# Transformer block with SSM, attention, expert mixture, depooling and quantised feed-forward

A Trainium2 kernel in raw Bass, and a series of changes to it. Each change is traced through the code, then its result is given.

The kernel runs its layers as a sequence of functions, each opening one or more `nc.Block`s in which the engines run separate programs ordered by semaphores. `normalise` writes the transposed activations `k.nT` as a high and a low part, and the projections multiply them with split weights on TensorE, accumulating in `k.ps`. For attention, a `Heads` object holds `Q` and `K` in float16 with `NSLOT` = 4 batch slots and `V` in float32. `self_project` writes projected rows to DRAM in a loop of `NB` = 4 blocks and fills the constant parts of the buffers. `attention` then loads one batch at a time into a slot, adds the negated maximum as row `shift` of `Q`, and pipelines scores, exponentials and outputs over 8 batches.

## The inputs

The reference program's inputs, by name, type and shape:

~~~text
x: float32 [8, 256, 256]
ctx_2048: float32 [8, 256, 512]
mask_BxS2_fk1: float32 [8, 256]
mask_BxS2_if0: int32 [8, 256]
L0_attn_W_alpha_w: float32 [256, 256]
L0_attn_W_alpha_b: float32 [256]
L0_attn_W_B_w: float32 [256, 256]
L0_attn_W_B_b: float32 [256]
L0_attn_W_C_w: float32 [256, 256]
L0_attn_W_C_b: float32 [256]
L0_attn_D_param: float32 [256]
L0_attn_ln_w: float32 [256]
L0_attn_ln_b: float32 [256]
L0_xattn_W_src: float32 [512, 512]
L0_xattn_b_src: float32 [512]
L0_xattn_W_tgt: float32 [256, 256]
L0_xattn_b_tgt: float32 [256]
L0_xattn_W_out: float32 [256, 512]
L0_xattn_b_out: float32 [256]
L0_ffn_Wg: float32 [256, 8]
L0_ffn_W1: float32 [8, 256, 352]
L0_ffn_W2: float32 [8, 256, 352]
L0_ffn_W3: float32 [8, 352, 256]
L0_ffn_Ws1: float32 [256, 704]
L0_ffn_Ws2: float32 [256, 704]
L0_ffn_Ws3: float32 [704, 256]
L1_attn_W_query: float32 [16, 256, 16]
L1_attn_W_key: float32 [16, 256, 16]
L1_attn_W_val: float32 [16, 256, 16]
L1_attn_W_out: float32 [16, 16, 256]
L1_xattn_W_in: float32 [256, 256]
L1_xattn_b_in: float32 [256]
L1_xattn_g_res: float32 [256]
L1_xattn_g_init: float32 [512]
L1_ffn_clip_x: float32 [1]
L1_ffn_clip_down: float32 [1]
L1_ffn_w_gate: float32 [704, 256]
L1_ffn_w_up: float32 [704, 256]
L1_ffn_w_down: float32 [256, 704]
~~~

## The kernel

This version passes the check below. Parts that the changes do not touch are left out, as marked.

~~~python
from contextlib import ExitStack
import numpy as np
import concourse.bass as bass
from concourse import mybir
F32, F16, BF16, I32 = mybir.dt.float32, mybir.dt.float16, mybir.dt.bfloat16, mybir.dt.int32
ALU = mybir.AluOpType
ACT = mybir.ActivationFunctionType
AX = mybir.AxisListType.X
ds = bass.ds
P = 128
B, S, D, CD = 8, 256, 256, 512
T = B * S
NT = T // P
BLK = 512
NB = T // BLK
TB = BLK // P
KD, KC = D // P, CD // P
E, H = 8, 352
EA = E + 2
HCH = [(0, 128), (128, 128), (256, 96)]
NHC = len(HCH)
HS = 2 * H
QCH = [(0, 128), (128, 128), (256, 128), (384, 128), (512, 96), (608, 96)]
EPS = 1e-5
WS = 64.0
NEG = -60000.0
QMAX = 127.0
MAGIC = 1.5 * 2.0 ** 23
SW = {}
# ... lines 30 to 33 left out
NSW = sum(k * m for _, k, m in SW.values())
NEW = 2 * KD * H + NHC * D
V_LNW, V_LNB, V_BA, V_BB, V_BTGT, V_BSRC, V_GRES = 0, 2, 4, 6, 8, 10, 12
R_BC, R_D, R_BV, R_BO, R_BIN, R_GI = range(6)
LOGP = np.float32(-0.001)
DT = float(-np.log(-np.expm1(LOGP)))
# ... lines 40 to 47 left out
def peeled(eng, n, step):
    step(0)
    with eng.Fori(1, n) as i:
        step(i)
PASSES = ((0, 0), (0, 1), (1, 0))
def prepare(nc, k, a):
    with ExitStack() as ctx:
        stage = ctx.enter_context(nc.sbuf_tensor("stage", [P, NSW], F32))
        x_in = ctx.enter_context(nc.semaphore("x_in"))
        w_in = [ctx.enter_context(nc.semaphore(f"w_in{i}")) for i in range(8)]
        high = ctx.enter_context(nc.semaphore("w_high"))
        low = ctx.enter_context(nc.semaphore("w_low"))
        made = ctx.enter_context(nc.semaphore("const_made"))
# ... lines 61 to 64 left out
        def _(sp):
            for lo, hi, piece_in in zip(cuts, cuts[1:], w_in):
                sp.dma_start(stage[:, lo:hi], a["sw"][:, lo:hi]).then_inc(piece_in, 16)
            sp.dma_start(k.X[:], a["x"].rearrange("(n p) d -> p n d", p=P)).then_inc(x_in, 16)
            sp.dma_start(k.vec[:], a["vec"]).then_inc(x_in, 16)
            for r in range(6):
                sp.dma_start(k.rows[:, r, :], a["rows"][r:r + 1, :].to_broadcast([P, D])).then_inc(x_in, 16)
            sp.wait_ge(x_in, 16 * 8)
        @block.scalar
        def _(act):
            for i, (lo, hi) in enumerate(zip(cuts, cuts[1:])):
                act.wait_ge(w_in[i], 16)
                nc.scalar.activation(k.sw[0][:, lo:hi], stage[:, lo:hi], ACT.Copy, scale=WS).then_inc(high, 1)
        @block.vector
        def _(dve):
            nc.vector.memset(k.ones[:], 1.0)
            nc.vector.memset(k.ones16[:], 1.0)
            for i, (lo, hi) in enumerate(zip(cuts, cuts[1:])):
                dve.wait_ge(high, i + 1)
                nc.vector.scalar_tensor_tensor(k.sw[1][:, lo:hi], stage[:, lo:hi], WS, k.sw[0][:, lo:hi],
                                               ALU.mult, ALU.subtract).then_inc(low, 1)
        @block.gpsimd
        def _(pool):
            nc.gpsimd.memset(k.ident[:], 0.0).then_inc(made, 1)
            nc.gpsimd.memset(k.half[:], -0.5).then_inc(made, 1)
            pool.wait_ge(made, 1)
            nc.gpsimd.affine_select(out=k.ident[:], in_=k.ident[:], compare_op=ALU.not_equal, fill=1.0,
                                    base=0, pattern=[[-1, P]], channel_multiplier=1).then_inc(made, 1)
            pool.wait_ge(made, 3)
            nc.gpsimd.tensor_copy(k.identb[:], k.ident[:]).then_inc(made, 1)
def layer_stats(nc, k, tag, ctx, second):
    sem = lambda n: ctx.enter_context(nc.semaphore(f"{tag}_{n}"))
# ... lines 97 to 121 left out
def normalise(nc, k, tag, second=False, w=None, b=None):
    with ExitStack() as ctx:
        sem = lambda n: ctx.enter_context(nc.semaphore(f"{tag}_{n}"))
        xn = ctx.enter_context(nc.sbuf_tensor(f"{tag}_xn", [P, NT, D], F32))
        full = ctx.enter_context(nc.sbuf_tensor(f"{tag}_full", [P, 2, KD, BLK], F32))
# ... lines 127 to 130 left out
        def _(dve):
            dve_stats(dve)
            dve.wait_ge(k.s_fac, 1)
            with dve.Fori(0, NT) as t:
                nc.vector.tensor_scalar(xn[:, ds(t, 1), :], k.X[:, ds(t, 1), :], k.mv[:, ds(t, 1), 0],
                                        k.fac[:, ds(t, 1)], ALU.subtract, ALU.mult).then_inc(s_xn, 1)
            for i in range(NB):
                dve.wait_ge(s_high, i + 1)
                nc.vector.tensor_tensor(k.nT[1][:, :, i * BLK:(i + 1) * BLK], full[:, i % 2],
                                        k.nT[0][:, :, i * BLK:(i + 1) * BLK], ALU.subtract).then_inc(s_low, 1)
        @block.gpsimd
        def _(pool):
            pool_stats(pool)
        @block.tensor
        def _(pe):
            for i in range(NB):
                if i >= 2:
                    pe.wait_ge(s_full, KD * (i - 1))
                pe.wait_ge(s_xn, TB * (i + 1))
                for c in range(KD):
                    for j in range(TB):
                        t = nc.tensor.transpose(k.ps[:, 2 * (i % 2) + c, j * P:(j + 1) * P],
                                                xn[:, i * TB + j, c * P:(c + 1) * P], k.ident[:])
                    t.then_inc(s_turned, 1)
        @block.scalar
        def _(act):
            for i in range(NB):
                if i >= 2:
                    act.wait_ge(s_low, i - 1)
                for c in range(KD):
                    act.wait_ge(s_turned, KD * i + c + 1)
                    nc.scalar.activation(full[:, i % 2, c, :], k.ps[:, 2 * (i % 2) + c, :], ACT.Identity,
                                         scale=1.0 if w is None else k.vec[:, w + c:w + c + 1],
                                         bias=0.0 if b is None else k.vec[:, b + c:b + c + 1]).then_inc(s_full, 1)
                act.wait_ge(s_full, KD * (i + 1))
                nc.scalar.activation(k.nT[0][:, :, i * BLK:(i + 1) * BLK], full[:, i % 2], ACT.Copy).then_inc(s_high, 1)
def ssm(nc, k):
    with ExitStack() as ctx:
        sb = lambda n, s, d=F32: ctx.enter_context(nc.sbuf_tensor("ssm_" + n, s, d))
        sem = lambda n: ctx.enter_context(nc.semaphore("ssm_" + n))
# ... lines 171 to 176 left out
        AU = (("a", V_BA, ACT.Sigmoid, alpha), ("b", V_BB, ACT.Identity, u))
        @block.tensor
        def _(pe):
# ... lines 180 to 192 left out
            def y(i):
                pe.wait_ge(s_low, i + 1)
                wait(pe, s_x, TB * i)
                for j in range(TB):
# ... lines 197 to 211 left out
        def _(act):
            with act.Fori(0, NB) as i:
                for m, (_, bias, fn, dst) in enumerate(AU):
                    for c in range(KD):
                        act.wait_ge(s_au, 4 * i + 2 * m + c + 1)
                        nc.scalar.activation(dst[:, c, ds(i * BLK, BLK)], k.ps[:, 2 * m + c, :], fn,
                                             scale=1.0 / WS, bias=k.vec[:, bias + c:bias + c + 1]).then_inc(s_evac, 1)
        @block.gpsimd
        def _(pool):
            with pool.Fori(0, NB) as i:
                cols = ds(i * BLK, BLK)
                pool.wait_ge(s_scan, 4 * i + 4)
                nc.gpsimd.tensor_copy(h_split[0][:, :, cols], h[:, :, cols]).then_inc(s_high, 1)
                pool.wait_ge(s_high, i + 1)
                nc.gpsimd.tensor_tensor(h_split[1][:, :, cols], h[:, :, cols], h_split[0][:, :, cols],
                                        ALU.subtract).then_inc(s_low, 1)
        @block.vector
        def _(dve):
# ... lines 230 to 236 left out
            def residual(i):
                for j in range(TB):
# ... lines 239 to 242 left out
                    dve.wait_ge(s_res, 4 * n + 1)
                    nc.vector.tensor_tensor(res[:, 1, :], res[:, 0, :], k.rows[:, R_D, :], ALU.mult).then_inc(s_res, 1)
                    dve.wait_ge(s_res, 4 * n + 2)
                    nc.vector.tensor_tensor(res[:, 0, :], res[:, 1, :], k.X[:, ds(n, 1), :], ALU.add).then_inc(s_res, 1)
                    dve.wait_ge(s_res, 4 * n + 3)
                    nc.vector.tensor_tensor(res[:, 1, :], res[:, 0, :], k.rows[:, R_BC, :], ALU.add).then_inc(s_res, 1)
                    dve.wait_ge(s_res, 4 * n + 4)
                    dve.wait_ge(s_y, n + 1)
# ... lines 251 to 263 left out
def cross_project(nc, k, a, A):
    with ExitStack() as ctx:
        sb = lambda n, s, d=F32: ctx.enter_context(nc.sbuf_tensor("xp_" + n, s, d))
        sem = lambda n: ctx.enter_context(nc.semaphore("xp_" + n))
# ... lines 268 to 282 left out
        UNITS = (("tgt", 0, V_BTGT), ("tgt", 1, V_BTGT + 1), ("src", 0, V_BSRC), ("src", 1, V_BSRC + 1))
# ... lines 284 to 297 left out
        def _(pe):
            def two_blocks(ii):
                for s in range(2):
                    i = 2 * ii + s
                    for m, (name, c, _) in enumerate(UNITS):
# ... lines 303 to 305 left out
                        for kc in range(KD if name == "tgt" else KC):
                            src = (lambda p: k.nT[p][:, kc, ds(i * BLK, BLK)]) if name == "tgt" else \
                                  (lambda p: (ctx_h, ctx_l)[p][:, s, kc, :])
                            mm = three_pass(nc, k.ps[:, m % 2, :], lambda p: weight(k, name, kc, p)[:, c * P:(c + 1) * P],
                                            src, kc == 0, kc == (KD if name == "tgt" else KC) - 1)
                        mm.then_inc(s_qk, 1)
                    for j in range(TB):
                        wait(pe, s_vt, TB * i + j - 1)
                        for kc in range(KC):
                            mm = three_pass(nc, k.ps[:, 2 + j % 2, 0:D], lambda p: (ctx_h, ctx_l)[p][:, s, kc, j * P:(j + 1) * P],
                                            lambda p: weight(k, "src", kc, p)[:, D:2 * D], kc == 0, kc == KC - 1)
                        mm.then_inc(s_v, 1)
                        wait(pe, s_x, TB * i + j - 1)
                        for kc in range(KD):
# ... lines 320 to 324 left out
        def _(act):
            for i in range(NB):
                act.wait_ge(s_ctx[i % 2], 16 * (i // 2 + 1))
                if i >= 2:
                    act.wait_ge(s_v, TB * (i - 1))
                nc.scalar.activation(ctx_h[:, i % 2], ctx_in[:, i % 2], ACT.Copy).then_inc(s_ch, 1)
                for m, (_, _, v) in enumerate(UNITS):
                    n = 4 * i + m
                    act.wait_ge(s_qk, n + 1)
                    if n >= 2:
                        act.wait_ge(s_masked, n - 1)
# ... lines 336 to 338 left out
                    if n >= 4:
                        act.wait_ge(s_out[m], 32 * i)
                    nc.scalar.activation(qk_h[:, m, :], masked[:, n % 2, :], ACT.Copy).then_inc(s_high, 1)
                for m in range(4):
                    act.wait_ge(s_low, 4 * i + m + 1)
                    for p, part in enumerate((qk_h, qk_l)):
                        act.dma_start(A.rows_of(k.xqk, m, p)[:, :, i * BLK:(i + 1) * BLK], part[:, m, :]).then_inc(s_out[m], 16)
# ... lines 346 to 348 left out
        def _(dve):
# ... lines 350 to 353 left out
            for i in range(NB):
                for m in range(4):
                    n = 4 * i + m
                    dve.wait_ge(s_biased, n + 1)
                    if n >= 2:
                        dve.wait_ge(s_low, n - 1)
                    nc.vector.tensor_tensor(masked[:, n % 2, :], biased[:, n % 2, :], mask_row[:, i * BLK:(i + 1) * BLK],
                                            ALU.mult).then_inc(s_masked, 1)
                for j in range(TB):
                    n = TB * i + j
                    dve.wait_ge(s_v, n + 1)
                    if n >= 2:
                        dve.wait_ge(s_vm, n - 1)
                    nc.vector.scalar_tensor_tensor(vtmp[:, n % 2, :], k.ps[:, 2 + j % 2, 0:D], 1.0 / WS, k.rows[:, R_BV, :],
                                                   ALU.mult, ALU.add).then_inc(s_vt, 1)
                    dve.wait_ge(s_xb, n + 1)
                    dve.wait_ge(s_o, n + 1)
                    nc.vector.scalar_tensor_tensor(k.X[:, n, :], k.ps[:, 4 + j % 2, 0:D], 1.0 / WS, k.X[:, n, :],
                                                   ALU.mult, ALU.add).then_inc(s_x, 1)
        @block.gpsimd
        def _(pool):
            A.fill(nc, pool, s_fill)
            for i in range(NB):
                pool.wait_ge(s_ch, i + 1)
                nc.gpsimd.tensor_tensor(ctx_l[:, i % 2], ctx_in[:, i % 2], ctx_h[:, i % 2], ALU.subtract).then_inc(s_cl, 1)
                for j in range(TB):
                    n = TB * i + j
                    nc.gpsimd.tensor_tensor(k.X[:, n, :], k.X[:, n, :], k.rows[:, R_BO, :], ALU.add).then_inc(s_xb, 1)
                for m in range(4):
                    n = 4 * i + m
                    pool.wait_ge(s_high, n + 1)
                    nc.gpsimd.tensor_tensor(qk_l[:, m, :], masked[:, n % 2, :], qk_h[:, m, :], ALU.subtract).then_inc(s_low, 1)
                for j in range(TB):
                    n = TB * i + j
                    pool.wait_ge(s_vt, n + 1)
                    nc.gpsimd.tensor_scalar(k.V[:, n, :], vtmp[:, n % 2, :], k.mask_col[:, n:n + 1], None, ALU.mult).then_inc(s_vm, 1)
class Heads:
    def __init__(self, nc, k, ctx, tag, heads, dim, masked):
        sb = lambda n, s, d=F32: ctx.enter_context(nc.sbuf_tensor(tag + n, s, d))
        self.tag, self.heads, self.dim, self.masked = tag, heads, dim, masked
        self.top = 96 if masked else 64
        self.shift = self.top + 1
        self.groups = heads // 4
        self.units = 2 * self.groups
        self.wide = S if dim < 32 else 2 * S
        self.Q, self.K = sb("Q", [P, NSLOT * heads, S], F16), sb("K", [P, NSLOT * heads, S], F16)
        self.V = sb("Vb", [P, 2, 2, heads * 32])
    def rows_of(self, qk, m, part):
        n = P // self.dim
        return qk[m // 2, (m % 2) * n:(m % 2 + 1) * n, part * self.dim:(part + 1) * self.dim, :]
    def fill(self, nc, pool, filled):
        fills = ([(self.Q[96:P, :, :], 1.0), (self.K[96:P, :, :], 1.0)] if self.masked else
                 [(self.Q[:], 0.0), (self.K[0:64, :, :], 0.0), (self.K[64:P, :, :], 1.0)])
        if self.dim < 32:
            fills.append((self.V[:], 1.0))
        for n, (where, value) in enumerate(fills):
            nc.gpsimd.memset(where, value).then_inc(filled, 1)
            pool.wait_ge(filled, n + 1)
NSLOT = 4
def has(b, before=0, after=0):
    return not isinstance(b, int) or (b >= before and b + after < B)
def over_batches(eng, step):
    step(0, 0)
    step(1, 1)
    with eng.Fori(1, B // 2 - 1) as i:
        step(2 * i, 0)
        step(2 * i + 1, 1)
    step(B - 2, 0)
    step(B - 1, 1)
def attention(nc, k, A, qk, wname, wk0, negmask):
    tag, heads, dim, top, shift = A.tag, A.heads, A.dim, A.top, A.shift
    Q, K, V, G, UN = A.Q, A.K, A.V, A.groups, A.units
    MU = 2 * UN
    HALF = UN // 2
    NC = G * S
    scale = float(dim) ** -0.5
    loads = 5 if negmask is not None else 4
    den_row = 0 if dim == 32 else dim
    with ExitStack() as ctx:
        sb = lambda n, s, d=F32: ctx.enter_context(nc.sbuf_tensor(tag + n, s, d))
        sem = lambda n: ctx.enter_context(nc.semaphore(tag + n))
        pT = sb("pT", [P, 2, 4 * S])
        nmx = sb("nmx", [P, 2, 2, heads])
        nmT = sb("nmT", [heads, 2, S], F16)
        sums = sb("sums", [P, 2, A.wide // S, NC])
        den, rec = sb("den", [P, heads * S // P]), sb("rec", [P, heads * S // P])
        rec_d = nc.dram_tensor(tag + "rec_d", (4, NC), F32, kind="Internal").ap()
        recb = sb("recb", [P, NC])
        o = sb("o", [P, NC])
        oh, ol = sb("oh", [P, NC], F16), sb("ol", [P, NC], F16)
        s_load, s_nmin = [sem("load0"), sem("load1")], [sem("nmin0"), sem("nmin1")]
        s_v, s_mx, s_red, s_turn, s_nmT = (sem(n) for n in ("v", "mx", "red", "turn", "nmT"))
        s_st, s_exp, s_pv, s_sum, s_rec, s_o, s_oh, s_ol, s_out, s_x = (sem(n) for n in ("st", "exp", "pv", "sum", "rec", "o", "oh", "ol", "out", "x"))
        s_den, s_recw, s_recr = (sem(n) for n in ("den", "recw", "recr"))
        block = ctx.enter_context(nc.Block())
        @block.sync
        def _(sp):
            def load(b, s):
                sl = (b % NSLOT) * heads
                cols = b * S
                if not isinstance(b, int):
                    sl, cols = sp.snap(sl), sp.snap(cols)
                wait(sp, s_pv, UN * (b - NSLOT + 1))
                for dst, row, src, lo, hi in ((Q, 0, 0, 0, 2), (Q, 2 * dim, 0, 0, 1), (K, 0, 1, 0, 1), (K, dim, 1, 0, 2)):
                    sp.dma_start(dst[row:row + (hi - lo) * dim, ds(sl, heads), :],
                                 qk[src, :, lo * dim:hi * dim, ds(cols, S)].rearrange("h r t -> r h t")).then_inc(s_load[s], 16)
                if negmask is not None:
                    sp.dma_start(K[top:top + 1, ds(sl, heads), :],
                                 negmask[ds(b, 1), :].rearrange("o (h s) -> o h s", h=1).to_broadcast([1, heads, S])).then_inc(s_load[s], 16)
            def maxima(b, s):
                sl = (b % NSLOT) * heads
                if not isinstance(b, int):
                    sl = sp.snap(sl)
                sp.wait_ge(s_nmT, b + 1)
                sp.dma_start(Q[shift:shift + 1, ds(sl, heads), :], nmT[:, s, :]).then_inc(s_nmin[s], 16)
            def gather(b, s):
                sp.wait_ge(s_sum, G * b + G)
# ... lines 471 to 493 left out
        def _(pool):
            def values(b, s):
                wait(pool, s_pv, UN * (b - 1))
                nc.gpsimd.tensor_copy(V[:, s].rearrange("p c (h d) -> p c h d", d=32)[:, :, :, 0:dim],
                                      k.V[:, ds(2 * b, 2), :].rearrange("p c (h d) -> p c h d", d=dim)).then_inc(s_v, 1)
            def low(b):
                pool.wait_ge(s_oh, b + 1)
                nc.gpsimd.tensor_tensor(ol[:], o[:], oh[:], ALU.subtract).then_inc(s_ol, 1)
            def step(b, s):
                if has(b, after=1):
                    values(b + 1, 1 - s)
                if has(b, before=2):
                    low(b - 2)
            values(0, 0)
            over_batches(pool, step)
            low(B - 2)
            low(B - 1)
        @block.tensor
        def _(pe):
# ... lines 513 to 552 left out
            def output(b, part):
                if part == 0:
                    pe.wait_ge(s_ol, b + 1)
                    pe.wait_ge(s_nmT, min(b + 4, B) if isinstance(b, int) else b + 4)
                for piece in (2 * part, 2 * part + 1):
                    tc, g = piece // G, piece % G
# ... lines 559 to 563 left out
            def step(b, s):
                pe.wait_ge(s_nmin[s], 8 * b + 16 - 8 * s)
                pe.wait_ge(s_v, b + 1)
                sl, sl1, sl2 = slot_of(b, 0), slot_of(b + 1, 1), slot_of(b + 2, 2)
                scores(b, sl, 0)
# ... lines 569 to 589 left out
            for m in range(UN):
                max_unit(1, heads, m)
            over_batches(pe, step)
            for b in (B - 2, B - 1):
# ... lines 594 to 598 left out
        def _(act):
            def turned(b, s):
                act.wait_ge(s_turn, b + 1)
                if has(b, before=2):
                    act.wait_ge(s_nmin[s], 8 * b - 8 * s)
                nc.scalar.activation(nmT[:, s, :], k.ps[0:heads, 7, 0:S], ACT.Copy).then_inc(s_nmT, 1)
            def high(b):
                act.wait_ge(s_o, b + 1)
                wait(act, s_out, b)
                nc.scalar.activation(oh[:], o[:], ACT.Copy).then_inc(s_oh, 1)
            def step(b, s):
                for u in range(UN):
# ... lines 611 to 616 left out
                    if u == 1 and has(b, before=2):
                        high(b - 2)
            turned(0, 0)
            over_batches(act, step)
            high(B - 2)
            high(B - 1)
        @block.vector
        def _(dve):
            def reduce(b, s, m):
                tc, hp = m // (heads // 2), m % (heads // 2)
                dve.wait_ge(s_mx, MU * b + m + 1)
                if m == 0 and has(b, before=2):
# ... lines 629 to 644 left out
                nc.vector.tensor_tensor(o[:], sums[:, s, 0, :], recb[:], ALU.mult).then_inc(s_o, 1)
            def residual(b):
                dve.wait_ge(s_out, b + 1)
                nc.vector.scalar_tensor_tensor(k.X[:, ds(2 * b, 2), :], k.ps[:, 7, :].rearrange("p (c d) -> p c d", c=2),
                                               1.0 / WS, k.X[:, ds(2 * b, 2), :], ALU.mult, ALU.add).then_inc(s_x, 1)
            def step(b, s):
                for u in range(UN):
                    if u < HALF and has(b, after=1):
                        for e in range(2):
                            reduce(b + 1, 1 - s, UN + 2 * u + e)
                    if u >= HALF and has(b, after=2):
                        for e in range(2):
                            reduce(b + 2, s, 2 * (u - HALF) + e)
                    if u == UN - 1 and has(b, before=2):
                        residual(b - 2)
                    if u % 2 == 1:
                        collect(b, s, u // 2)
                    if u == 0 and has(b, before=2):
                        divide(b - 2, s)
                    if u == HALF and has(b, before=1):
                        invert(b - 1)
            for m in range(MU):
                reduce(0, 0, m)
            for m in range(UN):
                reduce(1, 1, m)
            over_batches(dve, step)
            divide(B - 2, 0)
            invert(B - 1)
            residual(B - 2)
            divide(B - 1, 1)
            residual(B - 1)
def self_project(nc, k, A):
    with ExitStack() as ctx:
        sem = lambda n: ctx.enter_context(nc.semaphore("mp_" + n))
        qk_h = ctx.enter_context(nc.sbuf_tensor("mp_qk_h", [P, 4, BLK], F16))
        qk_l = ctx.enter_context(nc.sbuf_tensor("mp_qk_l", [P, 4, BLK], F16))
        s_qk, s_high, s_low, s_v, s_vout, s_fill = sem("qk"), sem("high"), sem("low"), sem("v"), sem("vout"), sem("fill")
        s_out = [sem(f"out{m}") for m in range(4)]
        block = ctx.enter_context(nc.Block())
        @block.tensor
        def _(pe):
            def one_block(i):
                for m, (name, c) in enumerate((("q", 0), ("q", 1), ("k", 0), ("k", 1))):
                    wait(pe, s_low, 4 * i)
                    for kc in range(KD):
                        mm = three_pass(nc, k.ps[:, m, :], lambda p: weight(k, name, kc, p)[:, c * P:(c + 1) * P],
                                        lambda p: k.nT[p][:, kc, ds(i * BLK, BLK)], kc == 0, kc == KD - 1)
                    mm.then_inc(s_qk, 1)
                for j in range(TB):
                    wait(pe, s_vout, TB * i)
                    for kc in range(KD):
                        mm = three_pass(nc, k.ps[:, 4 + j, 0:D], lambda p: k.nT[p][:, kc, ds(i * BLK + j * P, P)],
                                        lambda p: weight(k, "v", kc, p), kc == 0, kc == KD - 1)
                    mm.then_inc(s_v, 1)
            peeled(pe, NB, one_block)
        @block.scalar
        def _(act):
            def one_block(i):
                for m in range(4):
                    act.wait_ge(s_qk, 4 * i + m + 1)
                    wait(act, s_out[m], 32 * i)
                    nc.scalar.activation(qk_h[:, m, :], k.ps[:, m, :], ACT.Copy, scale=1.0 / WS).then_inc(s_high, 1)
                for j in range(TB):
                    act.wait_ge(s_v, TB * i + j + 1)
                    nc.scalar.activation(k.V[:, ds(i * TB + j, 1), :], k.ps[:, 4 + j, 0:D], ACT.Copy,
                                         scale=1.0 / WS).then_inc(s_vout, 1)
            peeled(act, NB, one_block)
        @block.vector
        def _(dve):
            with dve.Fori(0, NB) as i:
                for m in range(4):
                    dve.wait_ge(s_high, 4 * i + m + 1)
                    nc.vector.scalar_tensor_tensor(qk_l[:, m, :], k.ps[:, m, :], 1.0 / WS, qk_h[:, m, :],
                                                   ALU.mult, ALU.subtract).then_inc(s_low, 1)
        @block.gpsimd
        def _(pool):
            A.fill(nc, pool, s_fill)
        @block.sync
        def _(sp):
            with sp.Fori(0, NB) as i:
                for m in range(4):
                    sp.wait_ge(s_low, 4 * i + m + 1)
                    for p, part in enumerate((qk_h, qk_l)):
                        sp.dma_start(A.rows_of(k.mqk, m, p)[:, :, ds(i * BLK, BLK)], part[:, m, :]).then_inc(s_out[m], 16)
            for m in range(4):
                sp.wait_ge(s_out[m], 32 * NB)
def route(nc, k):
    with ExitStack() as ctx:
        sb = lambda n, s, d=F32: ctx.enter_context(nc.sbuf_tensor("rt_" + n, s, d))
        sem = lambda n: ctx.enter_context(nc.semaphore("rt_" + n))
        L, m1, d, ex = sb("L", [P, NT, E]), sb("m1", [P, NT]), sb("d", [P, NT, E]), sb("ex", [P, NT, E])
        gt, eq, rank = sb("gt", [P, NT, E, E]), sb("eq", [P, NT, E, E]), sb("rank", [P, NT, E])
        before = sb("before", [P, E, E])
        s_l, s_step, s_ex, s_before = sem("logits"), sem("step"), sem("ex"), sem("before")
        block = ctx.enter_context(nc.Block())
        @block.gpsimd
        def _(pool):
            nc.gpsimd.memset(before[:], 1.0).then_inc(s_before, 1)
            pool.wait_ge(s_before, 1)
            nc.gpsimd.affine_select(out=before[:], in_=before[:], compare_op=ALU.is_gt, fill=0.0, base=0,
                                    pattern=[[1, E], [-1, E]], channel_multiplier=0).then_inc(s_before, 1)
        @block.tensor
        def _(pe):
            for t in range(NT):
                for kc in range(KD):
                    mm = three_pass(nc, k.ps[:, 0, t * E:(t + 1) * E], lambda p: k.nT[p][:, kc, t * P:(t + 1) * P],
                                    lambda p: weight(k, "g", kc, p), kc == 0, kc == KD - 1)
            mm.then_inc(s_l, 1)
        @block.scalar
        def _(act):
            act.wait_ge(s_step, 3)
            nc.scalar.activation(ex[:], d[:], ACT.Exp).then_inc(s_ex, 1)
        @block.vector
        def _(dve):
# ... lines 759 to 763 left out
            def of(x, kind):
                v = x.rearrange("p t (e o) -> p t e o", o=1) if kind == "e" else x.rearrange("p t (o j) -> p t o j", o=1)
                return v.to_broadcast([P, NT, E, E])
            dve.wait_ge(s_l, 1)
# ... lines 768 to 785 left out
def expert_ffn(nc, k, a):
    NS = NB * EA
    with ExitStack() as ctx:
        sb = lambda n, s, d=F32: ctx.enter_context(nc.sbuf_tensor("ex_" + n, s, d))
        sem = lambda n: ctx.enter_context(nc.semaphore("ex_" + n))
# ... lines 791 to 793 left out
        hh, hl = sb("hh", [P, 2, NHC, BLK], F16), sb("hl", [P, 2, NHC, BLK], F16)
        s_gu, s_gate, s_hid, s_high, s_low, s_y, s_x = (sem(n) for n in ("gu", "gate", "hid", "high", "low", "y", "x"))
        s_win, s_wh, s_wl = [sem("win0"), sem("win1")], sem("wh"), sem("wl")
        block = ctx.enter_context(nc.Block())
        @block.sync
        def _(sp):
            def load(e, s):
                sp.dma_start(stage[:, s, :], a["mw"][:, ds(e * NEW, NEW)]).then_inc(s_win[s], 16)
            load(0, 0)
            load(1, 1)
            with sp.Fori(1, EA // 2) as i:
                for s in range(2):
                    sp.wait_ge(s_wl, 2 * i + s - 1)
                    load(2 * i + s, s)
        @block.tensor
        def _(pe):
            def gate_up(n, s):
                e, cols = n // NB, (n % NB) * BLK
                slot = (e % 2) * NEW
                if not isinstance(n, int):
# ... lines 814 to 823 left out
            def down(n, s):
                slot = ((n // NB) % 2) * NEW
                if not isinstance(n, int):
                    slot = pe.snap(slot)
                pe.wait_ge(s_low, NHC * n + NHC)
                for j in range(TB):
                    wait(pe, s_x, TB * n - TB + j + 1)
# ... lines 831 to 844 left out
        def _(act):
# ... lines 846 to 852 left out
            def one_step(n, s, first):
                for c, (_, w) in enumerate(HCH):
# ... lines 855 to 858 left out
                    if not first:
                        act.wait_ge(s_y, TB * n - TB)
                    nc.scalar.activation(hh[0:w, s, c, :], hid[0:w, q, :], ACT.Copy).then_inc(s_high, 1)
            def expert(e, s, last=False):
                for b in range(NB):
# ... lines 864 to 873 left out
        def _(pool):
            with pool.Fori(0, NS // 2) as i:
                for s in range(2):
                    for c, (_, w) in enumerate(HCH):
                        pool.wait_ge(s_high, 2 * NHC * i + NHC * s + c + 1)
                        nc.gpsimd.tensor_tensor(hl[0:w, s, c, :], hid[0:w, (s + c) % 2, :], hh[0:w, s, c, :],
                                                ALU.subtract).then_inc(s_low, 1)
        @block.vector
        def _(dve):
# ... lines 883 to 886 left out
            def hidden(n, s):
                for c, (_, w) in enumerate(HCH):
                    q = (s + c) % 2
                    wait(dve, s_low, NHC * n + c - 1)
                    dve.wait_ge(s_gate, NHC * n + c + 1)
                    nc.vector.tensor_tensor(hid[0:w, q, :], k.ps[0:w, 2 * q + 1, :], gate[0:w, q, :], ALU.mult).then_inc(s_hid, 1)
# ... lines 893 to 913 left out
def cross_attention(nc, k, a):
    normalise(nc, k, "n1")
    with ExitStack() as ctx:
        A = Heads(nc, k, ctx, "xa", 8, 32, True)
# ... lines 918 to 923 left out
def self_attention(nc, k, a):
    normalise(nc, k, "n3")
    with ExitStack() as ctx:
        A = Heads(nc, k, ctx, "ma", 16, 16, False)
        self_project(nc, k, A)
        attention(nc, k, A, k.mqk, "mo", 0, None)
def depool(nc, k, a):
    normalise(nc, k, "n4", second=True, w=V_GRES)
    with ExitStack() as ctx:
        sb = lambda n, s, d=F32: ctx.enter_context(nc.sbuf_tensor("dp_" + n, s, d))
        sem = lambda n: ctx.enter_context(nc.semaphore("dp_" + n))
# ... lines 935 to 947 left out
        def _(sp):
            sp.dma_start(patch_i[:], a["patch"]).then_inc(s_patch, 16)
            sp.dma_start(cx[:], a["ctx"].rearrange("(n p) d -> p n d", p=P)).then_inc(s_cx, 16)
        @block.scalar
        def _(act):
            act.wait_ge(s_cx, 16)
            for t in range(NT):
                if t:
                    act.wait_ge(s_ss, t)
                nc.scalar.activation(junk[:], cx[:, t, :], ACT.Square, accum_out=ss[:, t:t + 1]).then_inc(s_ss, 1)
            for b in range(B):
                act.wait_ge(s_arg, b + 1)
                if b >= 2:
                    act.wait_ge(s_y, 2 * (b - 1))
                nc.scalar.activation(M[:, b % 2], dist[:], ACT.Exp, scale=-DT).then_inc(s_M, 1)
        @block.gpsimd
        def _(pool):
            step = [0]
            def then(ins):
                step[0] += 1
                ins.then_inc(s_rs, 1)
                pool.wait_ge(s_rs, step[0])
            for t in range(NT):
                nc.gpsimd.tensor_tensor(k.X[:, t, :], k.X[:, t, :], k.rows[:, R_BIN, :], ALU.add).then_inc(s_bin, 1)
            pool.wait_ge(s_ss, NT)
            then(nc.gpsimd.tensor_scalar(ss[:], ss[:], 1.0 / CD, EPS, ALU.mult, ALU.add))
            then(nc.gpsimd.tensor_tensor(ss[:], ss[:], k.half[:], ALU.pow))
            then(nc.gpsimd.tensor_scalar(ss[:], ss[:], float(np.exp(LOGP)), None, ALU.mult))
# ... lines 976 to 1063 left out
def quant_ffn(nc, k, a, out):
    NQ = len(QCH)
    RMAX = bass.bass_isa.ReduceOp.max
    with ExitStack() as outer:
        keep = lambda n, s, d=F32: outer.enter_context(nc.sbuf_tensor("q_" + n, s, d))
# ... lines 1069 to 1077 left out
        with ExitStack() as ctx:
            sb = lambda n, s, d=F32: ctx.enter_context(nc.sbuf_tensor("q1_" + n, s, d))
            sem = lambda n: ctx.enter_context(nc.semaphore("q1_" + n))
            W = sb("W", [P, 2 * NQ * D + KD * HS])
# ... lines 1082 to 1086 left out
            PARTS = [(c * D, D, c) for c in range(2 * NQ)] + [(2 * NQ * D + c * HS, HS, 12 + c) for c in range(KD)]
            TURNS = [(m * NQ * D + c * D + kc * P, w, P, wguT[:, m, kc, lo:lo + w])
# ... lines 1089 to 1094 left out
            def _(sp):
                sp.dma_start(W[:, 0:NQ * D], a["wgate"].rearrange("p c d -> p (c d)")).then_inc(s_w, 16)
                sp.dma_start(W[:, NQ * D:2 * NQ * D], a["wup"].rearrange("p c d -> p (c d)")).then_inc(s_w, 16)
                sp.dma_start(W[:, 2 * NQ * D:], a["wdown"].rearrange("p c d -> p (c d)")).then_inc(s_w, 16)
                sp.dma_start(clip[:], a["clip"].to_broadcast([P, 2])).then_inc(s_w, 16)
                sp.wait_ge(s_scale, 1)
                for c in range(KD):
                    sp.dma_start(k.wsc[0:1, c * P:(c + 1) * P].rearrange("o p -> p o"), wsc[:, 12 + c:13 + c]).then_inc(s_row, 16)
                sp.wait_ge(s_row, 16 * KD)
                sp.dma_start(drow[:], k.wsc[0:1, :].to_broadcast([P, D])).then_inc(s_rowin, 16)
                sp.wait_ge(s_rowin, 16)
            @block.gpsimd
            def _(pool):
                pool_stats(pool)
                pool.wait_ge(s_pmax, 1)
                nc.gpsimd.partition_all_reduce(gmax[:, 0:1], pmax[:], P, RMAX).then_inc(s_gmax, 1)
            @block.scalar
            def _(act):
                act.wait_ge(s_w, 64)
                nc.scalar.activation(clip[:], clip[:], ACT.Sigmoid).then_inc(s_sig, 1)
                for n, (_, w_in, w_out, dst) in enumerate(TURNS):
                    act.wait_ge(s_tw, n + 1)
                    nc.scalar.activation(dst, k.ps[0:w_out if n >= 4 * NQ else P, n % 4, 0:P if n >= 4 * NQ else w_in],
                                         ACT.Copy).then_inc(s_evac, 1)
# ... lines 1119 to 1180 left out
        with ExitStack() as ctx:
            sem = lambda n: ctx.enter_context(nc.semaphore("q2_" + n))
            gate = ctx.enter_context(nc.sbuf_tensor("q2_gate", [P, 2, BLK], F32))
# ... lines 1184 to 1186 left out
            def _(pe):
                def one_block(i):
                    for c, (lo, w) in enumerate(QCH):
                        pair = 2 * (c % 2)
                        wait(pe, s_h, NQ * i + c - 1)
                        for m in range(2):
                            for kc in range(KD):
                                mm = nc.tensor.matmul(k.ps[0:w, pair + m, :], wguT[:, m, kc, lo:lo + w],
                                                      xqT[:, kc, ds(i * BLK, BLK)], start=kc == 0, stop=kc == KD - 1)
                        mm.then_inc(s_gu, 1)
                peeled(pe, NB, one_block)
            @block.scalar
            def _(act):
                def one_block(i):
                    for c, (lo, w) in enumerate(QCH):
                        act.wait_ge(s_gu, NQ * i + c + 1)
                        wait(act, s_h, NQ * i + c - 1)
                        nc.scalar.activation(gate[0:w, c % 2, :], k.ps[0:w, 2 * (c % 2), :], ACT.Silu,
                                             scale=wsc[0:w, c:c + 1]).then_inc(s_gate, 1)
                peeled(act, NB, one_block)
            @block.vector
            def _(dve):
                nc.vector.memset(hmax[:], 0.0).then_inc(s_max, 1)
                dve.wait_ge(s_max, 1)
                with dve.Fori(0, NB) as i:
                    for c, (lo, w) in enumerate(QCH):
                        dve.wait_ge(s_gate, NQ * i + c + 1)
                        nc.vector.scalar_tensor_tensor(hF[0:w, c, ds(i * BLK, BLK)], k.ps[0:w, 2 * (c % 2) + 1, :], wsc[0:w, NQ + c:NQ + c + 1],
                                                       gate[0:w, c % 2, :], ALU.mult, ALU.mult).then_inc(s_h, 1)
                        dve.wait_ge(s_h, NQ * i + c + 1)
                        nc.vector.tensor_reduce(hmax[0:w, ds(NQ * i + c, 1)], hF[0:w, c, ds(i * BLK, BLK)], AX, ALU.max,
                                                apply_absolute_value=True).then_inc(s_max, 1)
        with ExitStack() as ctx:
            sem = lambda n: ctx.enter_context(nc.semaphore("q3_" + n))
            pmax = ctx.enter_context(nc.sbuf_tensor("q3_pmax", [P, 1], F32))
            hq = ctx.enter_context(nc.sbuf_tensor("q3_hq", [P, NQ, T], BF16))
            y = ctx.enter_context(nc.sbuf_tensor("q3_y", [P, NT, D], F32))
# ... lines 1224 to 1227 left out
            def _(pool):
                pool.wait_ge(s_pmax, 1)
                nc.gpsimd.partition_all_reduce(gmax[:, 1:2], pmax[:], P, RMAX).then_inc(s_gmax, 1)
# ... lines 1231 to 1256 left out
            def _(act):
                for i in range(NB):
                    for c, (lo, w) in enumerate(QCH):
                        act.wait_ge(s_clip, NQ * i + c + 1)
                        nc.scalar.activation(hq[0:w, c, i * BLK:(i + 1) * BLK], hF[0:w, c, i * BLK:(i + 1) * BLK], ACT.Copy,
                                             bias=-MAGIC).then_inc(s_hq, 1)
            @block.tensor
            def _(pe):
                for t in range(NT):
                    pe.wait_ge(s_hq, NQ * (t // TB + 1))
                    if t >= 8:
                        pe.wait_ge(s_t, t - 7)
                    for c, (lo, w) in enumerate(QCH):
                        mm = nc.tensor.matmul(k.ps[:, t % 8, 0:D], hq[0:w, c, t * P:(t + 1) * P], wdT[0:w, c, :],
                                              start=c == 0, stop=c == NQ - 1)
                    mm.then_inc(s_y, 1)
            @block.sync
            def _(sp):
                o = out.rearrange("(n p) d -> p n d", p=P)
                for i in range(NB):
                    sp.wait_ge(s_res, TB * (i + 1))
                    sp.dma_start(o[:, i * TB:(i + 1) * TB, :], y[:, i * TB:(i + 1) * TB, :]).then_inc(s_out, 16)
                sp.wait_ge(s_out, 16 * NB)
def build(nc, a, out, stop=None):
    with ExitStack() as ctx:
        def sb(name, shape, dt=F32):
            return ctx.enter_context(nc.sbuf_tensor(name, shape, dt))
# ... lines 1284 to 1294 left out
        dram = lambda n, s, d: nc.dram_tensor(n, s, d, kind="Internal").ap()
# ... lines 1296 to 1300 left out
        k.ps = ctx.enter_context(nc.psum_tensor("ps", [P, 8, 512], F32))
# ... lines 1302 to 1304 left out
                def _(pool):
                    pool.sem_clear(range(first, 256))
        with nc.semaphore("first") as f:
# ... lines 1308 to 1319 left out
        for name, stage in stages:
            stage()
            if name == stop and name != "ffn":
                with nc.semaphore("dbg") as s, nc.Block() as block:
                    @block.sync
                    def _(sp):
                        sp.dma_start(out.rearrange("(n p) d -> p n d", p=P), k.X[:]).then_inc(s, 16)
                        sp.wait_ge(s, 16)
# ... lines 1328 to 1366 left out
def program(nc, arrays, stop=None):
    a = {n: nc.dram_tensor("in_" + n, v.shape, mybir.dt.from_np(v.dtype), kind="ExternalInput").ap() for n, v in arrays.items()}
    out = nc.dram_tensor("y", (T, D), F32, kind="ExternalOutput").ap()
# ... lines 1370 to 1380 left out
~~~

## The check

Each version is built for the chip and then run in the instruction-level simulator with its race detector on. The run must end, and the outputs must be finite and agree with the reference within bounds. A version can fail by a data race (a PSUM bank conflict among them), a semaphore race, a deadlock, NaN or inf, wrong values, a read of memory that it has not written, or a refusal by the build. The simulator fills memory that was never written with NaN and refuses most reads of bytes that still belong to an earlier tile.

## Change 1, to the kernel above

~~~diff
--- before.py
+++ after.py
@@ -402,10 +402,7 @@
         n = P // self.dim
         return qk[m // 2, (m % 2) * n:(m % 2 + 1) * n, part * self.dim:(part + 1) * self.dim, :]
     def fill(self, nc, pool, filled):
-        fills = ([(self.Q[96:P, :, :], 1.0), (self.K[96:P, :, :], 1.0)] if self.masked else
-                 [(self.Q[:], 0.0), (self.K[0:64, :, :], 0.0), (self.K[64:P, :, :], 1.0)])
-        if self.dim < 32:
-            fills.append((self.V[:], 1.0))
+        fills = [(self.Q[96:P], 1.0), (self.K[96:P], 1.0)] if self.masked else [(self.Q[:], 0.0), (self.V[:], 1.0)]
         for n, (where, value) in enumerate(fills):
             nc.gpsimd.memset(where, value).then_inc(filled, 1)
             pool.wait_ge(filled, n + 1)
~~~

The change shortens the list in `Heads.fill`: the unmasked case now sets `Q` to 0.0 and `V` to 1.0 and no longer sets `K`, and the condition on `dim` goes. Two things are to be checked: whether `V` is still filled for exactly the heads that need it, and whether every row of `K` that the score matmuls read has been written before they read it.

`self_attention` builds `Heads(nc, k, ctx, "ma", 16, 16, False)` and `cross_attention` builds `Heads(nc, k, ctx, "xa", 8, 32, True)`. The old test `self.dim < 32` and the new branch on `self.masked` therefore select the same object. `V` is set to 1.0 for the 16 heads of `dim` 16 and left alone for the other case.

For the unmasked `K` the only writers left are the loads of `attention`. With `dim` 16, the entry `K, 0, 1, 0, 1` writes rows 0 to 15 and `K, dim, 1, 0, 2` writes rows 16 to 47. `negmask` is `None`, so row `top` gets no load.

`maxima` writes `Q` row `shift`, which is 65, and TensorE's `step` waits for `s_nmin[s]` before `scores`. A matmul is `lhsT.T @ rhs` (the Trainium skill, "TensorE: Matmul & The Clock Gate"), so row 65 of `Q` acts only through row 65 of `K`. Rows 48 to 127 of `K` have no writer, and the score matmuls read bytes there that this tensor never received.

Verdict: it reads memory that it has not written, or goes out of bounds.

Result: the version read memory that it had not written, or went out of bounds.

~~~text
RuntimeError: Attempt to read data for sbuf tensor maK (id: 80) accessed memory that's potentially conflicting with
  - ex_wl (line 786, 
~~~

## Change 2, to the kernel above

~~~diff
--- before.py
+++ after.py
@@ -402,13 +402,14 @@
         n = P // self.dim
         return qk[m // 2, (m % 2) * n:(m % 2 + 1) * n, part * self.dim:(part + 1) * self.dim, :]
     def fill(self, nc, pool, filled):
-        fills = ([(self.Q[96:P, :, :], 1.0), (self.K[96:P, :, :], 1.0)] if self.masked else
-                 [(self.Q[:], 0.0), (self.K[0:64, :, :], 0.0), (self.K[64:P, :, :], 1.0)])
-        if self.dim < 32:
-            fills.append((self.V[:], 1.0))
+        fills = [(self.Q[96:P], 1.0), (self.K[96:P], 1.0)] if self.masked else [(self.Q[:], 0.0), (self.V[:], 1.0)]
         for n, (where, value) in enumerate(fills):
             nc.gpsimd.memset(where, value).then_inc(filled, 1)
             pool.wait_ge(filled, n + 1)
+    def fill_slot(self, nc, slot, filled):
+        cols = ds(slot * self.heads, self.heads)
+        nc.vector.memset(self.K[0:64, cols, :], 0.0).then_inc(filled, 1)
+        nc.vector.memset(self.K[64:P, cols, :], 1.0).then_inc(filled, 1)
 NSLOT = 4
 def has(b, before=0, after=0):
     return not isinstance(b, int) or (b >= before and b + after < B)
@@ -678,7 +679,8 @@
         sem = lambda n: ctx.enter_context(nc.semaphore("mp_" + n))
         qk_h = ctx.enter_context(nc.sbuf_tensor("mp_qk_h", [P, 4, BLK], F16))
         qk_l = ctx.enter_context(nc.sbuf_tensor("mp_qk_l", [P, 4, BLK], F16))
-        s_qk, s_high, s_low, s_v, s_vout, s_fill = sem("qk"), sem("high"), sem("low"), sem("v"), sem("vout"), sem("fill")
+        s_qk, s_high, s_low, s_v, s_vout = (sem(n) for n in ("qk", "high", "low", "v", "vout"))
+        s_fill, s_fill_k = sem("fill"), sem("fill_k")
         s_out = [sem(f"out{m}") for m in range(4)]
         block = ctx.enter_context(nc.Block())
         @block.tensor
@@ -716,6 +718,7 @@
                     dve.wait_ge(s_high, 4 * i + m + 1)
                     nc.vector.scalar_tensor_tensor(qk_l[:, m, :], k.ps[:, m, :], 1.0 / WS, qk_h[:, m, :],
                                                    ALU.mult, ALU.subtract).then_inc(s_low, 1)
+                A.fill_slot(nc, i, s_fill_k)
         @block.gpsimd
         def _(pool):
             A.fill(nc, pool, s_fill)
~~~

The change moves the constant fill of the unmasked `K` from `Heads.fill` on GpSimd to a new `fill_slot`, called on VectorE once per iteration of the `self_project` loop. Two things are to be checked: whether the `fill_slot` calls together write every slot and partition of `K`, and whether those writes, counted on `s_fill_k`, are complete before `attention` loads rows into `K`.

The loop `with dve.Fori(0, NB) as i` runs `NB` = 2048 / 512 = 4 times, and `NSLOT` is 4. Call `i` covers `ds(slot * self.heads, self.heads)`, that is 16 columns from 16·i, so the four calls cover all 64 columns of `K`. Each call sets partitions 0 to 63 to 0.0 and 64 to 127 to 1.0. The unmasked `fill` now names only `Q` and `V`, so GpSimd and VectorE share no bytes, and the masked list keeps `Q[96:P]` and `K[96:P]`.

No line waits for the eight increments of `s_fill_k`. The first loads of `attention` belong to the next block, and the end of a block is what orders them. The kernel above shows this: the last VectorE write of `k.nT[1]` in `normalise` has no waiter in the printed loops, its semaphores close with its `ExitStack`, and TensorE in `self_project` reads `k.nT` waiting only on that function's own counts. That passes the race detector, so the `K` memsets too are complete before any load writes rows 0 to 47.

Verdict: it passes the check.

Result: the version passed the check.

## Change 3, to the kernel above

~~~diff
--- before.py
+++ after.py
@@ -402,9 +402,11 @@
         n = P // self.dim
         return qk[m // 2, (m % 2) * n:(m % 2 + 1) * n, part * self.dim:(part + 1) * self.dim, :]
     def fill(self, nc, pool, filled):
-        fills = ([(self.Q[96:P, :, :], 1.0), (self.K[96:P, :, :], 1.0)] if self.masked else
-                 [(self.Q[:], 0.0), (self.K[0:64, :, :], 0.0), (self.K[64:P, :, :], 1.0)])
-        if self.dim < 32:
+        two_ones = float(np.array([1.0, 1.0], np.float16).view(np.float32)[0])
+        rows = [(self.Q[96:P], two_ones), (self.K[96:P], two_ones)] if self.masked else \
+               [(self.Q[:], 0.0), (self.K[0:64], 0.0), (self.K[64:P], two_ones)]
+        fills = [(where.bitcast(F32), value) for where, value in rows]
+        if not self.masked:
             fills.append((self.V[:], 1.0))
         for n, (where, value) in enumerate(fills):
             nc.gpsimd.memset(where, value).then_inc(filled, 1)
@@ -678,7 +680,8 @@
         sem = lambda n: ctx.enter_context(nc.semaphore("mp_" + n))
         qk_h = ctx.enter_context(nc.sbuf_tensor("mp_qk_h", [P, 4, BLK], F16))
         qk_l = ctx.enter_context(nc.sbuf_tensor("mp_qk_l", [P, 4, BLK], F16))
-        s_qk, s_high, s_low, s_v, s_vout, s_fill = sem("qk"), sem("high"), sem("low"), sem("v"), sem("vout"), sem("fill")
+        s_qk, s_high, s_low, s_v, s_vout = (sem(n) for n in ("qk", "high", "low", "v", "vout"))
+        s_fill = sem("fill")
         s_out = [sem(f"out{m}") for m in range(4)]
         block = ctx.enter_context(nc.Block())
         @block.tensor
~~~

The change makes `Heads.fill` write `Q` and `K` through float32 views, with `two_ones` holding a pair of float16 ones, keys the `V` fill on `masked`, and splits a semaphore line. Two things are to be checked: whether each `bitcast(F32)` view covers exactly the bytes of its float16 slice, and whether the bits of `two_ones` reach `K` and the masked `Q` as two float16 ones.

`Q` and `K` have the shape `[P, NSLOT * heads, S]` in F16 with `S` = 256, so the innermost run is 512 bytes, or 128 float32 words. Each slice cuts partitions only: `self.Q[96:P]`, `self.K[96:P]`, `self.K[0:64]`, `self.K[64:P]`. The view therefore starts at the tensor's own start in each partition and holds whole words. The element-size rule asks that this start be a multiple of 4 bytes (the Trainium skill, "SBUF — State Buffer"), and every tensor whose shape is printed takes whole words in each partition. `V` is appended after the list of views and is already F32. Its condition `not self.masked` holds for the `"ma"` heads, whose `dim` is 16, and fails for the `"xa"` heads of `dim` 32.

A float16 one is 0x3C00, so `two_ones` carries 0x3C003C00, a normal float32 that passes through a Python float and back unchanged. The memset writes float32 to a float32 view, so each word holds two float16 ones, and 0.0 holds two zeros. The waits count 4 fills unmasked and 2 masked. The split line still creates `fill` after `vout`, so `s_fill` exists before `A.fill` runs.

Verdict: it passes the check.

Result: the version passed the check.
